# A change to a kernel

A Trainium2 kernel in raw Bass. Each change is traced through the code before it is run; then its result is given, and at the end why.

## The inputs

From the reference program:

~~~python
kernel_name = 'mk_adaln_attn_ffn_d1_seqx_r4_2ea6de'
~~~

The reference program's inputs, by name, type and shape:

~~~text
x: float32 [8, 256, 1024]
itok_B_0_23: int32 [8]
itok_B_3_7: int32 [8]
L0_cond_W: float32 [1024, 1024]
L0_cond_b: float32 [1024]
L0_cond_lora_As: float32 [32, 1024, 16]
L0_cond_lora_Bs: float32 [32, 16, 1024]
L0_attn_w_q: float32 [1024, 1024]
L0_attn_w_k: float32 [1024, 256]
L0_attn_w_v: float32 [1024, 256]
L0_attn_w_o: float32 [1024, 1024]
L0_cond2_weight: float32 [8, 1024, 1024]
L0_ffn_router_w: float32 [4, 1024]
L0_ffn_A: float32 [4, 16, 1024]
L0_ffn_B: float32 [4, 1024, 16]
~~~

## The kernel

This version passes the check below. Parts that the changes do not touch are left out, as marked.

~~~python
from contextlib import ExitStack
import numpy as np
import concourse.bass as bass
from concourse import mybir
P = 128
B, T, D = 8, 256, 1024
KT = D // P
H, G, HD = 32, 8, 32
HG = H // G
NKV = G * HD
NQKV = D + 2 * NKV
R = 16
LORA_SCALE = 2.0
E = 4
ER = E * R
EC = ER + E
FFN_SCALE = 4.0
T2 = 2 * T
PAIRS = B // 2
ATT_SCALE = float(HD) ** -0.5
F32 = mybir.dt.float32
F32R = mybir.dt.float32r
I32 = mybir.dt.int32
# ... lines 24 to 51 stand in the diff
    w_raw = at("w_raw", [P, KT, D], F32, R1)
# ... lines 53 to 62 stand in the diff
    w_landed = [sem(f"w_landed{k}") for k in range(KT)]
    q_landed = [sem(f"q_landed{k}") for k in range(KT)]
# ... lines 65 to 69 left out
    tile_hi, tile_lo = sem("tile_hi"), sem("tile_lo")
    bp_hi_done, bp_done, bp_stored = sem("bp_hi_done"), sem("bp_done"), sem("bp_stored")
# ... lines 72 to 74 left out
    st.b_used, st.bias_done, st.bp_stored, st.brow_stored = b_used, bias_done, bp_stored, brow_stored
    st.tile_lo, st.bp_done, st.brow_done, st.ones_set = tile_lo, bp_done, brow_done, ones_set
    def by_batch(ap):
        return ap.rearrange("p k b r -> p b k r")
    def bank(j, m):
        return (m + 2 * j) % 8
    def sync(sp, ahead):
# ... lines 82 to 92 left out
        for j in range(CHUNKS):
# ... lines 94 to 98 left out
            else:
                ahead(sp)
# ... lines 101 to 107 stand in the diff
        pool.memset(ones[:], 1.0).then_inc(ones_set, 1)
        pool.wait_ge(idx_landed, 32)
        for b in range(B):
            slot = pool.value_load(idx_sb[0:1, b:b + 1], min_val=0, max_val=31)
            pool.dma_start(bt_raw[:, b], lora_BT[bass.ds(slot, 1)].rearrange("s p k r -> p (s k) r")
                           ).then_inc(bt_landed, 16)
    def scalar(act, ahead):
# ... lines 115 to 117 left out
        for k in range(KT):
            split_q(0, k)
            act.wait_ge(w_landed[k], 16)
            nc.scalar.activation(w_hi[:, k], w_raw[:, k], ACT.Copy).then_inc(w_hi_done, 1)
        act.wait_ge(bt_landed, 16 * B)
        nc.scalar.activation(by_batch(bt_hi[:]), bt_raw[:], ACT.Copy).then_inc(bt_hi_done, 1)
# ... lines 124 to 143 stand in the diff
        def split_q(j, k):
            dve.wait_ge(q_hi_done, KT * j + k + 1)
            dve.tensor_tensor(q_lo[:, k], q_raw[:, k], f(q_hi[:, k]), ALU.subtract).then_inc(q_lo_done, 1)
# ... lines 147 to 166 left out
        dve.tensor_tensor(by_batch(bt_lo[:]), bt_raw[:], by_batch(f(bt_hi[:])), ALU.subtract).then_inc(bt_lo_done, 1)
        dve.wait_ge(id_landed, 16)
        for j in range(CHUNKS):
            accumulate(j)
            if j == CHUNKS - 1:
# ... lines 172 to 187 stand in the diff
    def tensor(pe):
        def first_row_tile():
            for i, (w, q) in enumerate(((w_hi, q_hi), (w_hi, q_lo), (w_lo, q_hi))):
# ... lines 191 to 199 left out
        for j in range(CHUNKS):
# ... lines 201 to 225 left out
            for k in range(KT):
                for i, (b, q) in enumerate(((bt_hi, q_hi), (bt_hi, q_lo), (bt_lo, q_hi))):
                    mm = pe.matmul(psF[:, bank(j, 0)], b[:, k].rearrange("p b r -> p (b r)"), q[:, k],
# ... lines 229 to 232 left out
            pe.wait_ge(tile_lo, KT * j + 2)
            pe.wait_ge(acc_done, 2 * KT * (j + 1))
            pe.matmul(psF[0:2, bank(j, 1)], ones[:, 0:2], acc[:], start=True, stop=True).then_inc(bias_done, 1)
# ... lines 236 to 262 stand in the diff
    for w in WORK[n % STEPS][part] if n < N else []:
        p = n // STEPS + (w[0] == "+")
        u, _, ks = w.lstrip("+").partition(":")
        first, end = (int(v) for v in ks.split("-")) if ks else (0, KT)
        if p < PAIRS:
# ... lines 268 to 283 stand in the diff
    QS = 3
    st = Stage()
# ... lines 286 to 300 stand in the diff
    psP = ctx.enter_context(nc.psum_tensor("psP", [P, 2, 512], F32))
    psS = ctx.enter_context(nc.psum_tensor("psS", [P, 2, 512], F32))
    psT = ctx.enter_context(nc.psum_tensor("psT", [P, 2, 512], F32))
    psO = ctx.enter_context(nc.psum_tensor("psO", [P, 2, T], F32))
    psM = ctx.enter_context(nc.psum_tensor("psM", [P, 512], F32))
    x_landed = [sem(f"x_landed{k}") for k in range(KT)]
# ... lines 307 to 313 stand in the diff
    q_dup = [sem(f"q_dup{j}") for j in range(QS)]
    s_done, s_max = sem("s_done"), sem("s_max")
# ... lines 316 to 319 left out
    sum_done, pv_done, o_copied = sem("sum_done"), sem("pv_done"), sem("o_copied")
    den_landed, rden_done, rden_stored = sem("den_landed"), sem("rden_done"), sem("rden_stored")
    o_stored = [sem(f"o_stored{i}") for i in range(2)]
    st.proj_done, st.proj_act, st.proj_dve, st.s_max = proj_done, proj_act, proj_dve, s_max
    st.exp_done, st.pv_done, st.o_copied, st.o_stored = exp_done, pv_done, o_copied, o_stored
# ... lines 325 to 327 left out
    def where(n):
        s = n % STEPS
# ... lines 330 to 335 stand in the diff
        for i in range(2):
            sp.wait_ge(o_stored[i], 32 * G * (p + 1))
# ... lines 338 to 354 left out
    def split_x_hi(act, p, k):
        act.wait_ge(x_landed[k], 16 * (p + 1))
        nc.scalar.activation(x[:, k, 0], x_raw[:, k, 1], ACT.Copy).then_inc(x_hi_done, 1)
    def split_x_lo(dve, p, k):
        dve.wait_ge(x_hi_done, KT * p + k + 1)
# ... lines 360 to 375 stand in the diff
            load_x(sp, 0, k)
# ... lines 377 to 385 left out
            split_a_lo(dve, 0)
# ... lines 387 to 400 stand in the diff
            elif u[0] == "k":
                sp.dma_start(f(k_stack[32:64, :, 4 * j:4 * j + 4]),
                             f(k_stack[0:32, :, 4 * j:4 * j + 4])).then_inc(k_dup[j], 16)
        def step(n):
# ... lines 405 to 409 left out
            if 1 <= n <= N:
                _, _, c, slot = where(n - 1)
                sp.wait_ge(rows_done, n)
                for part in range(2):
                    sp.dma_start(f(q_stack[96 + part:97 + part, slot, c].rearrange("p h t -> p (h t)")),
                                 nmax_rows[8 * part:8 * part + 8, (n - 1) % 2]).then_inc(rows_landed[(n - 1) % 2], 16)
# ... lines 416 to 422 stand in the diff
                sp.wait_ge(o_copied, n - 2)
                o, b = o_sb[(n - 3) % 2], 2 * po + co
                sp.dma_start(oT[b, :, go], o[:, 0]).then_inc(o_stored[(n - 3) % 2], 16)
                sp.dma_start(den_scratch[b, :, go], o[0:P:HD, 1]).then_inc(o_stored[(n - 3) % 2], 16)
            if p and n < N and s == 5:
# ... lines 428 to 434 stand in the diff
            ahead.sync(sp, n)
        sp.wait_ge(before.bp_stored, 32 * CHUNKS)
        sp.wait_ge(before.brow_stored, 16 * CHUNKS)
# ... lines 438 to 442 left out
    def gpsimd(pool):
        def load_a(p):
            for c in range(2):
                slot = pool.value_load(idx_sb[0:1, 2 * p + c:2 * p + c + 1], min_val=0, max_val=31)
                pool.dma_start(a_raw[:, c], lora_A[bass.ds(slot, 1)].rearrange("s p k r -> p (s k) r")
# ... lines 448 to 454 stand in the diff
        pool.wait_ge(before.bias_done, CHUNKS)
        pool.memset(f(k_stack[96:98]), 1.0).then_inc(filled, 1)
# ... lines 457 to 463 stand in the diff
                if n and hp == 0:
                    pool.wait_ge(pv_done, n)
                heads = slice(hp * T2, (hp + 1) * T2)
# ... lines 467 to 479 stand in the diff
                ins = nc.scalar.activation(to(h), both(psP[32 * h:32 * h + 32, bank(p, u)]), ACT.Copy)
                if h == 1:
                    ins.then_inc(half_hi, 1)
            ins.then_inc(proj_act, 1)
# ... lines 484 to 487 left out
        def copy_q(p, g):
            slot, read_by = (G * p + g) % QS, 2 * (G * p + g - QS) + 1
            if read_by >= 0:
                act.wait_ge(st_done, TILES * (read_by + 1))
            copy_heads(p, f"q{g}", lambda h: q_stack[0:32, slot, :, h])
# ... lines 493 to 506 stand in the diff
            if i == 0 and n:
                act.wait_ge(pv_done, n)
            nc.scalar.activation(probs[:, i % 2, (i // 2) * 512:(i // 2 + 1) * 512], psT[:, i % 2],
                                 ACT.Exp, scale=ATT_SCALE).then_inc(exp_done, 1)
# ... lines 511 to 515 left out
        def step(n):
            p, s = n // STEPS, n % STEPS
            more = n < N and p + 1 < PAIRS
            if 1 <= n <= N:
                act.wait_ge(turned, n)
                nc.scalar.activation(nmax_rows[:, (n - 1) % 2], psM[0:16, 0:P], ACT.Copy).then_inc(rows_done, 1)
            if 2 <= n <= N + 1:
                exp(n - 2, 0)
# ... lines 524 to 533 stand in the diff
                exp(n - 2, 3)
# ... lines 535 to 548 stand in the diff
    def vector(dve):
# ... lines 550 to 568 stand in the diff
                slot = (G * p + j) % QS
                lows(p, u, lambda h: q_stack[32:64, slot, :, h], lambda h: q_stack[0:32, slot, :, h])
        def maxima(n, i):
            hp, qt = i // 2, i % 2
            dve.wait_ge(s_done, TILES * n + i + 1)
            dve.tensor_reduce(nmax[:, n % 2, 2 * hp:2 * hp + 2, qt], psS[:, i % 2].rearrange("p (h k) -> p h k", h=2),
                              AX.X, ALU.max, negate=True).then_inc(s_max, 1)
        def split_maxima(n):
# ... lines 577 to 580 left out
            dve.tensor_tensor(nmax_parts[:, n % 2, 8:16], flat, f(nmax_parts[:, n % 2, 0:8]),
                              ALU.subtract).then_inc(nmax_lo, 1)
        def step(n):
            p, s = n // STEPS, n % STEPS
            more = n < N and p + 1 < PAIRS
            if n < N:
# ... lines 587 to 596 stand in the diff
                maxima(n, 2)
                maxima(n, 3)
                split_maxima(n)
            if p and n < N and s == 6:
# ... lines 601 to 614 stand in the diff
    def tensor(pe):
# ... lines 616 to 646 stand in the diff
            i = BLOCKS.index(u)
            out = psP[:, bank(p, u)]
            for k in range(first, end):
                for n_, (w, part) in enumerate(((0, 0), (0, 1), (1, 0))):
                    mm = pe.matmul(out, wq[:, i, w, k * P:(k + 1) * P], x[:, k, part],
                                   start=(k == 0 and n_ == 0), stop=False)
                if u == "q7":
                    mm.then_inc(x_used, 1)
            if end == KT:
# ... lines 656 to 686 stand in the diff
            if n or i >= 2:
                pe.wait_ge(s_max, TILES * n + i - 1)
            for j in range(2):
                mm = pe.matmul(psS[:, i % 2, j * T:(j + 1) * T], q_stack[0:96, slot, c, 2 * hp + j, qt * P:(qt + 1) * P],
                               k_stack[0:96, c, g], start=True, stop=True)
            mm.then_inc(s_done, 1)
        def scores_t(n, i):
            p, g, c, slot = where(n)
            hp, kt = i // 2, i % 2
# ... lines 696 to 702 left out
        def outputs(n):
            p, g, c, _ = where(n)
            pe.wait_ge(exp_done, TILES * (n + 1))
# ... lines 706 to 715 stand in the diff
                mm = pe.matmul(psO[HD * h:HD * h + HD, 1], ones[:], p_sum[:, h * T:(h + 1) * T], start=True, stop=True)
            mm.then_inc(pv_done, 1)
# ... lines 718 to 722 left out
        def step(n):
# ... lines 724 to 737 left out
            run_work(n, 1)
# ... lines 739 to 748 stand in the diff
    st.sync, st.gpsimd, st.scalar, st.vector, st.tensor = sync, gpsimd, scalar, vector, tensor
    st.load_den, st.invert, st.store_rden = load_den, invert, store_rden
    return st
def finish_stage(nc, sem, at, ctx, wq, id_sb, idx_sb, before, ahead, xT, oT, rden_scratch, Wo, cond2, RA, ffn_B, outT):
    RAW, SPLIT = 4, 2
    ROWS_AT = [[0], [1], [2], [3], [4], [5], [6, 7], []]
    YT = KT // 2
    CH = 11
# ... lines 757 to 773 stand in the diff
    fb_stack = at("fb_stack", [P, D], F32R, R2 + 40960)
    g_t = at("g_t", [P, KT, EC], F32, R2 + 45056)
    mid = at("mid", [P, 2, EC], F32, R2 + 47232)
    shift, gate, losses = (at(name, [P, 2, E], F32, R2 + 51040 + 32 * i) for i, name in enumerate(("shift", "gate", "losses")))
# ... lines 778 to 784 left out
    psY = ctx.enter_context(nc.psum_tensor("psY", [P, 2, 512], F32))
    psX = ctx.enter_context(nc.psum_tensor("psX", [P, 2, 512], F32))
# ... lines 787 to 793 left out
    cond_hi_done, cond_lo_done, cond_used = sem("cond_hi_done"), sem("cond_lo_done"), sem("cond_used")
# ... lines 795 to 802 left out
    gated_hi_done, gated_lo_done = sem("gated_hi_done"), sem("gated_lo_done")
# ... lines 804 to 814 stand in the diff
        sp.wait_ge(before.rden_stored, 16 * (n // 2 + 1))
        for h in range(HG):
            sp.dma_start(rden_land(n % 2)[HD * h:HD * h + HD], rden_scratch[n, h:h + 1].to_broadcast([HD, G, T])
                         ).then_inc(o_landed[n % 2], 16)
        sp.dma_start(o_land(n % 2), oT[n]).then_inc(o_landed[n % 2], 16)
    def load_x(sp, n):
        sp.dma_start(x_sb[:, n % 2], xT[n]).then_inc(x_landed[n % 2], 16)
    def ahead_sync(sp, n):
        s = n - LAST
        for k in WO_LOAD.get(s, ()):
# ... lines 825 to 831 stand in the diff
        if s == 11:
            sp.wait_ge(before.x_used, KT * (PAIRS - 1) + 4)
# ... lines 834 to 840 left out
    def sync(sp):
# ... lines 842 to 860 left out
        store(B - 1)
        sp.wait_ge(stored, 16 * YT * B)
    def load_cond(pool, n, ks):
        slot = pool.value_load(idx_sb[0:1, n:n + 1], min_val=0, max_val=7)
# ... lines 865 to 871 stand in the diff
            load_cond(pool, n, range(RAW, KT) if n == 0 else range(KT))
# ... lines 873 to 882 left out
    def residual(dve, n, m):
# ... lines 884 to 887 left out
        dve.tensor_tensor(x_sb[:, c, m], x_sb[:, c, m], psW[:, m % 2, 0:T], ALU.add).then_inc(x2_done, 1)
    def w_o_tile(pe, n, m, ks):
        out = psW[:, m % 2, 0:T]
        if ks[0] == 0:
# ... lines 892 to 899 stand in the diff
            for i, (w, o) in enumerate(((0, 0), (0, 1), (1, 0))):
                mm = pe.matmul(out, wq[:, k, w, m * P:(m + 1) * P], o_part(n % 2, o)[:, k],
                               start=(k == 0 and i == 0), stop=(k == KT - 1 and i == 2))
        if ks[-1] == KT - 1:
            mm.then_inc(wo_done, 1)
    def cond_row_hi(act, r):
# ... lines 906 to 915 stand in the diff
        pe.wait_ge(cond_lo_done, r + 1)
        if k == 0:
            if n == 0:
                pe.wait_ge(ra_lo_done, 1)
# ... lines 920 to 926 stand in the diff
                               start=(k == 0 and i == 0), stop=(k == KT - 1 and i == 2))
        mm.then_inc(cond_used, 1)
# ... lines 929 to 1167 left out
    ahead.sync, ahead.gpsimd, ahead.scalar, ahead.vector = ahead_sync, ahead_gpsimd, ahead_scalar, ahead_vector
    ahead.tensor = ahead_tensor
# ... lines 1170 to 1172 left out
def build(nc, a, outT):
# ... lines 1174 to 1176 left out
    b_scratch = nc.dram_tensor("b_scratch", (2, P, NQKV), F32).ap()
    bb_scratch = nc.dram_tensor("bb_scratch", (2, NQKV), F32).ap()
    with ExitStack() as outer:
        def sem(name):
# ... lines 1181 to 1186 stand in the diff
        nmax = at("nmax", [P, 2, HG, 2], F32, SMALL + 736)
# ... lines 1188 to 1197 stand in the diff
                                  a["RA"], a["ffn_B"], outT)
# ... lines 1199 to 1234 left out
        "xT": tiles(np.swapaxes(x, 1, 2)),
# ... lines 1236 to 1239 left out
        "lora_A": tiles(np.asarray(L0_cond_lora_As)),
        "lora_BT": tiles(np.swapaxes(np.asarray(L0_cond_lora_Bs), 1, 2)),
# ... lines 1242 to 1259 left out
~~~

## The check

Each version is built for the chip and then run in the instruction-level simulator with its race detector on. The run must end, and the outputs must be finite and agree with the reference within bounds. A version can fail by a data race, a semaphore race, a deadlock, NaN or inf, wrong values, a read of memory that it has not written, or a refusal by the build. The simulator fills memory that was never written with NaN and refuses most reads of bytes that still belong to an earlier tile. The race detector takes semaphore waits and drains, with what follows from them, as order. Queue order serves between TensorE's matmuls and transposes, except in the row-tile case below; on another engine it does not order a compute instruction's write after an earlier compute instruction's read, whatever the distance. It also counts as data races, when nothing orders them, two engines on one PSUM bank and 32-partition quadrant, reads included; two matmuls from different row tiles of one tiling mode into one bank and quadrant; and two Pool instructions in which different Q7 cores both read or both write the same 16 partitions, the cores being counted from each operand's start partition. A wait on an engine's compute instruction covers its earlier compute instructions. Most reads of SBUF or PSUM bytes last written under another tensor's name are refused, padding included.

## Change 1, to the kernel above

~~~diff
--- before.py
+++ after.py
@@ -24,28 +24,33 @@
 ACT = mybir.ActivationFunctionType
 ALU = mybir.AluOpType
 AX = mybir.AxisListType
-BLOCKS = ["k0", "q0", "q1", "q2", "v0", "v1", "q3", "k1", "q4", "q5", "q6", "q7"]
+BLOCKS = ["k0", "q0", "q1", "q2", "q3", "k1", "q4", "q5", "q6", "q7", "v0", "v1"]
 NB = len(BLOCKS)
 CHUNKS = 3
 CB = NB // CHUNKS
+VB = BLOCKS.index("v0")
+VC = NKV + 4 * R
+V0 = 2 * R
 def columns(block):
     kind, j = block[0], int(block[1])
     return {"q": 0, "k": D, "v": D + NKV}[kind] + j * P
 def f(ap):
     return ap.bitcast(F32)
 BASE = 16512
-WQ = BASE
-SMALL = WQ + NB * 2 * D * 4
-R0 = SMALL + 1024
+SMALL = BASE
+WQ = SMALL + 1024
+VW = WQ + VB * 2 * D * 4
+E0 = WQ + NB * 2 * D * 4
+R0 = E0 + KT * 4 * R * 4
 R1 = R0 + 32768
-R2 = R1 + 22528
+R2 = R1 + 19968
 class Stage:
     pass
 def placer(nc):
     def at(name, shape, dt, offset):
         return nc.alloc_sbuf_tensor_at(name, shape, dt, offset=offset)
     return at
-def fold_stage(nc, sem, at, ctx, wq, id_sb, idx_sb, ones, W, Wqkv, bias, lora_BT, ident, idx, idx2_sb, idx2,
+def fold_stage(nc, sem, at, ctx, wq, v_hi, v_lo, id_sb, idx_sb, ones, W, Wqkv, bias, lora_BT, ident, idx, idx2_sb, idx2,
                b_scratch, bb_scratch):
     st = Stage()
     w_hi, w_lo = at("w_hi", [P, KT, D], F32R, R0), at("w_lo", [P, KT, D], F32R, R1)
@@ -53,10 +58,11 @@
     q_hi, q_lo = at("q_hi", [P, KT, 512], F32R, R1 + 32768), at("q_lo", [P, KT, 512], F32R, R1 + 49152)
     q_raw = at("q_raw", [P, KT, 512], F32, R1 + 49152)
     bt_hi, bt_lo = at("bt_hi", [P, KT, B, R], F32R, R1 + 65536), at("bt_lo", [P, KT, B, R], F32R, R1 + 69632)
-    bt_raw = at("bt_raw", [P, B, KT, R], F32, R1 + 73728)
-    bp = at("bp", [P, 2, 512], F32R, R1 + 73728)
-    acc = at("acc", [P, 512], F32, R1 + 77824)
-    brow = at("brow", [2, 512], F32R, R1 + 77824)
+    bt_raw = at("bt_raw", [P, B, KT, R], F32, WQ + 8 * 2 * D * 4)
+    bp_early, bp_last = at("bp_early", [P, 2, 512], F32R, WQ + 9 * 2 * D * 4), at("bp_last", [P, 2, 512], F32R, R1 + 61440)
+    bp = [bp_early, bp_early, bp_last]
+    acc = at("acc", [P, 512], F32, R1 + 73728)
+    brow = at("brow", [2, 512], F32R, R1 + 73728)
     bias_sb = at("bias_sb", [P, KT], F32, SMALL + 576)
     psF = ctx.enter_context(nc.psum_tensor("psF", [P, 8, 512], F32))
     idx_landed, id_landed, bias_landed = sem("idx_landed"), sem("id_landed"), sem("bias_landed")
@@ -101,7 +107,7 @@
             cols = slice(j * 512, (j + 1) * 512)
             sp.wait_ge(bp_done, j + 1)
             for part in range(2):
-                sp.dma_start(b_scratch[part, :, cols], f(bp[:, part])).then_inc(bp_stored, 16)
+                sp.dma_start(b_scratch[part, :, cols], f(bp[j][:, part])).then_inc(bp_stored, 16)
             sp.wait_ge(brow_done, j + 1)
             sp.dma_start(bb_scratch[:, cols], f(brow[:])).then_inc(brow_stored, 16)
     def gpsimd(pool):
@@ -124,20 +130,24 @@
         for j in range(CHUNKS):
             if j == CHUNKS - 1:
                 ahead(act, False)
+                act.wait_ge(bp_stored, 32 * j)
             for m in range(KT):
                 act.wait_ge(tile_done, KT * j + m + 1)
-                nc.scalar.activation(wq[:, CB * j:CB * (j + 1), 0, m * P:(m + 1) * P],
-                                     psF[:, bank(j, m)].rearrange("p (u c) -> p u c", u=CB),
-                                     ACT.Copy).then_inc(tile_hi, 1)
+                units = range(CB * j, CB * (j + 1))[:VB - CB * j]
+                ins = nc.scalar.activation(wq[:, units[0]:units[-1] + 1, 0, m * P:(m + 1) * P],
+                                           psF[:, bank(j, m), 0:P * len(units)].rearrange("p (u c) -> p u c", c=P), ACT.Copy)
+                if j == CHUNKS - 1:
+                    ins = nc.scalar.activation(v_hi[:, m, V0:V0 + NKV], psF[:, bank(j, m), P * len(units):512], ACT.Copy)
+                ins.then_inc(tile_hi, 1)
             if j + 1 < CHUNKS:
                 for k in range(KT):
                     split_q(j + 1, k)
             else:
                 ahead(act, True)
             act.wait_ge(b_used, KT * (j + 1))
-            if j:
-                act.wait_ge(bp_stored, 32 * j)
-            nc.scalar.activation(bp[:, 0], psF[:, bank(j, 0)], ACT.Copy).then_inc(bp_hi_done, 1)
+            if j == 1:
+                act.wait_ge(bp_stored, 32)
+            nc.scalar.activation(bp[j][:, 0], psF[:, bank(j, 0)], ACT.Copy).then_inc(bp_hi_done, 1)
             act.wait_ge(bias_done, j + 1)
             nc.scalar.activation(brow[:], psF[0:2, bank(j, 1)], ACT.Copy).then_inc(brow_hi_done, 1)
     def vector(dve, ahead):
@@ -172,16 +182,22 @@
                 ahead(dve, False)
             for m in range(KT):
                 dve.wait_ge(tile_hi, KT * j + m + 1)
-                units, cols = slice(CB * j, CB * (j + 1)), slice(m * P, (m + 1) * P)
-                dve.tensor_tensor(wq[:, units, 1, cols], psF[:, bank(j, m)].rearrange("p (u c) -> p u c", u=CB),
-                                  f(wq[:, units, 0, cols]), ALU.subtract).then_inc(tile_lo, 1)
+                units, cols = range(CB * j, CB * (j + 1))[:VB - CB * j], slice(m * P, (m + 1) * P)
+                u = slice(units[0], units[-1] + 1)
+                ins = dve.tensor_tensor(wq[:, u, 1, cols],
+                                        psF[:, bank(j, m), 0:P * len(units)].rearrange("p (u c) -> p u c", c=P),
+                                        f(wq[:, u, 0, cols]), ALU.subtract)
+                if j == CHUNKS - 1:
+                    ins = dve.tensor_tensor(v_lo[:, m], psF[:, bank(j, m), P * len(units):512],
+                                            f(v_hi[:, m, V0:V0 + NKV]), ALU.subtract)
+                ins.then_inc(tile_lo, 1)
             if j + 1 < CHUNKS:
                 for k in range(KT):
                     split_q(j + 1, k)
             else:
                 ahead(dve, True)
             dve.wait_ge(bp_hi_done, j + 1)
-            dve.tensor_tensor(bp[:, 1], psF[:, bank(j, 0)], f(bp[:, 0]), ALU.subtract).then_inc(bp_done, 1)
+            dve.tensor_tensor(bp[j][:, 1], psF[:, bank(j, 0)], f(bp[j][:, 0]), ALU.subtract).then_inc(bp_done, 1)
             dve.wait_ge(brow_hi_done, j + 1)
             dve.scalar_tensor_tensor(brow[:], f(brow[:]), id_sb[0:2, 1:2], psF[0:2, bank(j, 1)],
                                      ALU.mult, ALU.subtract).then_inc(brow_done, 1)
@@ -236,27 +252,28 @@
     st.sync, st.gpsimd, st.scalar, st.vector, st.tensor = sync, gpsimd, scalar, vector, tensor
     return st
 WORK = [
-    (["v0"], ["q2:0-4"]),
-    (["q2:4-6"], ["q2:6-8"]),
-    (["v1"], ["v2"]),
-    (["v3"], ["q3:0-4"]),
-    (["q3:4-8"], ["k1:0-4"]),
-    (["k1:4-8"], ["q4:0-3"]),
+    (["r0", "r1"], ["q2:0-3"]),
+    (["q2:3-6"], ["q2:6-8"]),
+    (["q3:0-2"], ["q3:2-5"]),
+    (["q3:5-8"], ["k1:0-2"]),
+    (["k1:2-4"], ["k1:4-6"]),
+    (["k1:6-8"], ["q4:0-3"]),
     (["q4:3-6"], ["q4:6-8"]),
     (["q5:0-3"], ["q5:3-5"]),
-    (["q5:5-8"], ["q6:0-3"]),
-    (["q6:3-6"], []),
-    (["q6:6-8"], ["q7:0-3"]),
-    (["q7:3-6"], []),
+    (["q5:5-8"], ["q6:0-2"]),
+    (["q6:2-4"], ["q6:4-6"]),
+    (["q6:6-8"], ["q7:0-2"]),
+    (["q7:2-4"], ["q7:4-6"]),
     (["q7:6-8"], []),
-    (["+u:0-4"], ["+u:4-8"]),
-    (["+k0"], ["+q0"]),
-    (["+q1:0-4"], ["+q1:4-8"]),
+    (["+v0:0-4", "+v1:0-4"], ["+v0:4-8", "+v1:4-8"]),
+    (["+v2", "+v3"], ["+t", "+k0"]),
+    (["+q0"], ["+q1"]),
 ]
-SEQ = ["u", "k0", "q0", "q1", "v0", "q2", "v1", "v2", "v3", "q3", "k1", "q4", "q5", "q6", "q7"]
+SEQ = ["v0", "v1", "v2", "v3", "t", "k0", "q0", "q1", "r0", "r1", "q2", "q3", "k1", "q4", "q5", "q6", "q7"]
 NS = len(SEQ)
-SEQ_DVE = [u for u in SEQ if u[0] != "v"]
-ND = len(SEQ_DVE)
+SEQ_ACT = [u for u in SEQ if u[0] != "r"]
+NA = len(SEQ_ACT)
+SEQ_QK = [u for u in SEQ if u[0] in "qk"]
 STEPS = 2 * G
 N = PAIRS * STEPS
 def work(n, part):
@@ -268,16 +285,11 @@
             yield p, u, first, end
 def finished(n, part):
     return [(p, u) for p, u, _, end in work(n, part) if end == KT]
-def evacuated(n, part):
-    if part:
-        return finished(n, 1)
-    late = [(p, u) for p, u in finished(n - 1, 0) if u == "v0"] if n else []
-    return late + [(p, u) for p, u in finished(n, 0) if u != "v0"]
 def unit(p, u):
     return NS * p + SEQ.index(u)
-def dve_unit(p, u):
-    return ND * p + SEQ_DVE.index(u)
-def attend_stage(nc, sem, at, ctx, wq, id_sb, idx_sb, ones, nmax, nmax_parts, before, ahead, xT, lora_A, b_scratch,
+def act_unit(p, u):
+    return NA * p + SEQ_ACT.index(u)
+def attend_stage(nc, sem, at, ctx, wq, v_hi, v_lo, id_sb, idx_sb, ones, nmax, nmax_parts, before, ahead, xT, lora_A, b_scratch,
                  bb_scratch, oT, den_scratch, rden_scratch):
     KK = 2
     TILES = 4
@@ -286,15 +298,14 @@
     x = at("x_hl", [P, KT, 2, T2], F32R, R0)
     x_raw = at("x_raw", [P, KT, 2, T2], F32, R0)
     p_sum = at("p_sum", [P, HG * T], F32, R1)
-    a_stack = at("a_stack", [P, 2, KT, 4 * R], F32R, R1 + 8192)
-    u_t = at("u_t", [32, T2], F32, R1 + 12288)
-    a_raw = at("a_raw", [P, 2, KT, R], F32, R1 + 12288)
-    u_stack = at("u_stack", [98, T2], F32R, R1 + 14336)
-    b_stack = at("b_stack", [98, NQKV], F32R, R1 + 16384)
+    u_stack = at("u_stack", [98, T2], F32R, R1 + 10240)
+    b_stack = at("b_stack", [98, NQKV], F32R, R1 + 12288)
+    a_raw = at("a_raw", [P, 2, KT, R], F32, R1 + 18432)
+    u_tok = at("u_tok", [P, TILES, 2, R], F32, R1 + 19456)
     k_stack = at("k_stack", [98, 2, G, T], F32R, R2)
     q_stack = at("q_stack", [98, QS, 2, HG, T], F32R, R2 + 16384)
     probs = at("probs", [P, KK, HG * T], F32, R2 + 40960)
-    v_sb = at("v_sb", [P, 2, KK, G, HD], F32, R2 + 49152)
+    v_sb = [at("v_sb0", [P, 2, KK, G, HD], F32, R1 + 6144), at("v_sb1", [P, 2, KK, G, HD], F32, R2 + 49152)]
     nmax_rows = at("nmax_rows", [16, 2, P], F32, R2 + 53248)
     o_sb = [at("o_sb0", [P, 2, T], F32, R1 + 4096), at("o_sb1", [P, 2, T], F32, R2 + 54272)]
     den_sb, rden_sb = at("den_sb", [P, P], F32, R2 + 56320), at("rden_sb", [P, P], F32, R2 + 56832)
@@ -307,7 +318,7 @@
     x_hi_done, x_lo_done, x_used = sem("x_hi_done"), sem("x_lo_done"), sem("x_used")
     a_landed, a_hi_done, a_lo_done = sem("a_landed"), sem("a_hi_done"), sem("a_lo_done")
     filled, b_landed = sem("filled"), sem("b_landed")
-    u_hi_done, u_dup_done, u_lo_done = sem("u_hi_done"), sem("u_dup_done"), sem("u_lo_done")
+    u_hi_done = sem("u_hi_done")
     proj_done, proj_act, proj_dve = sem("proj_done"), sem("proj_act"), sem("proj_dve")
     half_hi = sem("half_hi")
     k_dup = [sem(f"k_dup{j}") for j in range(2)]
@@ -330,6 +341,9 @@
         return n // STEPS, s // 2, s % 2, (n // 2) % QS
     def bank(p, u):
         return unit(p, u) % 2
+    def factor(c, low):
+        i = (NKV + V0 + low * R) if c == 0 else (1 - low) * R
+        return slice(i, i + R)
     def pair_rows(scratch, p):
         return scratch[2 * p:2 * p + 2].rearrange("b h g t -> (b h g t)").rearrange("(p i) -> p i", i=P)
     def load_den(sp, p):
@@ -360,16 +374,15 @@
         dve.tensor_tensor(x[:, k, 1], x_raw[:, k, 1], f(x[:, k, 0]), ALU.subtract).then_inc(x_lo_done, 1)
     def split_a_hi(act, p):
         act.wait_ge(a_landed, 32 * (p + 1))
-        if p == 0:
-            act.wait_ge(filled, 1)
+        if p:
+            act.wait_ge(proj_done, unit(p - 1, "v3") + 1)
         for c in range(2):
-            ins = nc.scalar.activation(a_stack[:, c, :, c * R:(c + 1) * R], a_raw[:, c], ACT.Copy)
+            ins = nc.scalar.activation(v_hi[:, :, factor(c, 0)], a_raw[:, c], ACT.Copy)
         ins.then_inc(a_hi_done, 1)
     def split_a_lo(dve, p):
         dve.wait_ge(a_hi_done, p + 1)
         for c in range(2):
-            ins = dve.tensor_tensor(a_stack[:, c, :, (2 + c) * R:(3 + c) * R], a_raw[:, c],
-                                    f(a_stack[:, c, :, c * R:(c + 1) * R]), ALU.subtract)
+            ins = dve.tensor_tensor(v_hi[:, :, factor(c, 1)], a_raw[:, c], f(v_hi[:, :, factor(c, 0)]), ALU.subtract)
         ins.then_inc(a_lo_done, 1)
     def ahead_sync(sp):
         for k in range(KT):
@@ -387,14 +400,14 @@
     def sync(sp):
         def load_b(p):
             if p:
-                sp.wait_ge(proj_done, unit(p, "u"))
+                sp.wait_ge(proj_done, unit(p, "v0"))
             for part, row in ((0, 0), (1, 32), (0, 64)):
                 sp.dma_start(f(b_stack[row:row + 32]), b_scratch[part, 32 * p:32 * p + 32]).then_inc(b_landed, 16)
             sp.dma_start(f(b_stack[96:98]), bb_scratch).then_inc(b_landed, 16)
         def double(p, u):
             j = int(u[1:] or 0)
             if u[0] in "qk":
-                sp.wait_ge(proj_act, unit(p, u) + 1)
+                sp.wait_ge(proj_act, act_unit(p, u) + 1)
             if u[0] == "q":
                 slot = (G * p + j) % QS
                 sp.dma_start(f(q_stack[64:96, slot]), f(q_stack[0:32, slot])).then_inc(q_dup[slot], 16)
@@ -416,7 +429,7 @@
             if more and s == 11:
                 for k in range(3, 6):
                     load_x(sp, p + 1, k)
-            for unit_ in evacuated(n, 0):
+            for unit_ in finished(n, 0):
                 double(*unit_)
             if n >= 3:
                 po, go, co, _ = where(n - 3)
@@ -428,7 +441,7 @@
                 load_den(sp, p - 1)
             if p and n < N and s == 7:
                 store_rden(sp, p - 1)
-            for unit_ in evacuated(n, 1):
+            for unit_ in finished(n, 1):
                 double(*unit_)
             if more and s == 13:
                 load_b(p + 1)
@@ -448,7 +461,7 @@
                                ).then_inc(a_landed, 16)
         pool.wait_ge(before.w_used, 6)
         load_a(0)
-        pool.memset(f(a_stack[:]), 0.0).then_inc(filled, 1)
+        pool.memset(u_tok[:], 0.0).then_inc(filled, 1)
         pool.wait_ge(filled, 1)
         pool.memset(f(u_stack[96:98]), -1.0).then_inc(filled, 1)
         pool.wait_ge(filled, 2)
@@ -457,7 +470,7 @@
         for n in range(N):
             p, s = n // STEPS, n % STEPS
             if s == 1 and p + 1 < PAIRS:
-                pool.wait_ge(u_lo_done, p + 1)
+                pool.wait_ge(a_lo_done, p + 1)
                 load_a(p + 1)
             for hp in range(2):
                 pool.wait_ge(exp_done, TILES * n + 2 * hp + 2)
@@ -467,13 +480,10 @@
                 pool.tensor_tensor(p_sum[:, heads], probs[:, 0, heads], probs[:, 1, heads], ALU.add).then_inc(sum_done, 1)
             ahead.gpsimd(pool, n + 2)
     def scalar(act):
-        def copy_u(p):
-            act.wait_ge(proj_done, unit(p, "u") + 1)
-            nc.scalar.activation(u_t[:], psP[32:64, bank(p, "u")], ACT.Copy).then_inc(proj_act, 1)
-            act.wait_ge(proj_dve, dve_unit(p, "u") + 1)
-            nc.scalar.activation(u_stack[0:32], u_t[:], ACT.Copy, scale=LORA_SCALE).then_inc(u_hi_done, 1)
-            act.wait_ge(u_hi_done, p + 1)
-            nc.scalar.activation(u_stack[32:64], f(u_stack[0:32]), ACT.Copy).then_inc(u_dup_done, 1)
+        def copy_t(p):
+            act.wait_ge(proj_done, unit(p, "t") + 1)
+            nc.scalar.activation(u_stack[0:32], psP[0:32, bank(p, "t")], ACT.Copy, scale=LORA_SCALE).then_inc(u_hi_done, 1)
+            nc.scalar.activation(u_stack[32:64], psP[0:32, bank(p, "t")], ACT.Copy, scale=LORA_SCALE).then_inc(proj_act, 1)
         def copy_heads(p, u, to):
             act.wait_ge(proj_done, unit(p, u) + 1)
             for h in range(HG):
@@ -493,14 +503,15 @@
         def copy_v(p, t):
             c = t // 2
             act.wait_ge(proj_done, unit(p, f"v{t}") + 1)
-            if p:
-                act.wait_ge(pv_done, STEPS * p + c - 1)
-            nc.scalar.activation(v_sb[:, c, t % 2], psP[:, bank(p, f"v{t}"), 0:NKV].rearrange("p (g d) -> p g d", g=G),
+            if p >= 2:
+                act.wait_ge(pv_done, STEPS * (p - 1))
+            nc.scalar.activation(v_sb[p % 2][:, c, t % 2],
+                                 psP[:, bank(p, f"v{t}"), c * V0:c * V0 + NKV].rearrange("p (g d) -> p g d", g=G),
                                  ACT.Copy).then_inc(proj_act, 1)
         def evacuate(p, u):
-            if u == "u":
-                copy_u(p)
-            else:
+            if u == "t":
+                copy_t(p)
+            elif u[0] != "r":
                 {"k": copy_k, "q": copy_q, "v": copy_v}[u[0]](p, int(u[1]))
         def exp(n, i):
             act.wait_ge(st_done, TILES * n + i + 1)
@@ -524,10 +535,10 @@
                 exp(n - 2, 1)
             if n >= 3:
                 copy_o(n - 3)
-            for unit_ in evacuated(n, 0):
+            for unit_ in finished(n, 0):
                 evacuate(*unit_)
-            for unit_ in evacuated(n, 1):
-                if unit_[1][0] == "v":
+            for unit_ in finished(n, 1):
+                if unit_[1][0] in "vt":
                     evacuate(*unit_)
             if 2 <= n <= N + 1:
                 exp(n - 2, 2)
@@ -535,14 +546,14 @@
             if more and s == 9:
                 split_a_hi(act, p + 1)
             if more:
-                for k in {11: range(0, 6), 12: range(6, KT)}.get(s, ()):
+                for k in {11: range(0, 3), 12: range(3, KT)}.get(s, ()):
                     split_x_hi(act, p + 1, k)
-            for unit_ in evacuated(n, 1):
-                if unit_[1][0] != "v":
+            for unit_ in finished(n, 1):
+                if unit_[1][0] not in "vt":
                     evacuate(*unit_)
             ahead.scalar(act, n)
         act.wait_ge(filled, 3)
-        for u in ("u", "k0", "q0", "q1"):
+        for u in ("v0", "v1", "v2", "v3", "t", "k0", "q0", "q1"):
             evacuate(0, u)
         for n in range(N + 3):
             step(n)
@@ -550,19 +561,29 @@
         def lows(p, u, to, hi):
             for h in range(HG):
                 if h == 0:
-                    dve.wait_ge(half_hi, 10 * p + [v for v in SEQ if v[0] in "qk"].index(u) + 1)
+                    dve.wait_ge(half_hi, len(SEQ_QK) * p + SEQ_QK.index(u) + 1)
                 if h == 2:
-                    dve.wait_ge(proj_act, unit(p, u) + 1)
+                    dve.wait_ge(proj_act, act_unit(p, u) + 1)
                 ins = dve.tensor_tensor(to(h), both(psP[32 * h:32 * h + 32, bank(p, u)]), f(hi(h)), ALU.subtract)
             ins.then_inc(proj_dve, 1)
         def evacuate(p, u):
             j = int(u[1:] or 0)
-            if u == "u":
-                dve.wait_ge(proj_act, unit(p, "u") + 1)
-                dve.tensor_tensor(u_t[:], psP[0:32, bank(p, "u")], u_t[:], ALU.add).then_inc(proj_dve, 1)
+            if u[0] == "v":
+                c, rows = j // 2, NKV * (1 - j // 2)
+                dve.wait_ge(proj_done, unit(p, u) + 1)
+                if p and j == 0:
+                    dve.wait_ge(proj_done, unit(p - 1, "t") + 1)
+                dve.tensor_reduce(u_tok[:, j, c], psP[:, bank(p, u), rows:rows + 2 * R].rearrange("p (h r) -> p r h", h=2),
+                                  AX.X, ALU.add).then_inc(proj_dve, 1)
+            elif u == "t":
                 dve.wait_ge(u_hi_done, p + 1)
-                dve.scalar_tensor_tensor(u_stack[64:96], u_t[:], LORA_SCALE, f(u_stack[0:32]),
-                                         ALU.mult, ALU.subtract).then_inc(u_lo_done, 1)
+                dve.scalar_tensor_tensor(u_stack[64:96], psP[0:32, bank(p, u)], LORA_SCALE, f(u_stack[0:32]),
+                                         ALU.mult, ALU.subtract).then_inc(proj_dve, 1)
+            elif u[0] == "r":
+                values = v_sb[p % 2][:, j].rearrange("p k g d -> p (k g d)")
+                dve.wait_ge(proj_done, unit(p, u) + 1)
+                dve.wait_ge(proj_act, act_unit(p, f"v{2 * j + 1}") + 1)
+                dve.tensor_tensor(values, values, psP[:, bank(p, u)], ALU.add).then_inc(proj_dve, 1)
             elif u[0] == "k":
                 lows(p, u, lambda i: k_stack[64:96, :, 4 * j + i], lambda i: k_stack[0:32, :, 4 * j + i])
             elif u[0] == "q":
@@ -587,10 +608,13 @@
                 maxima(n, 0)
                 maxima(n, 1)
             if more:
-                for k in {12: range(0, 6), 13: range(6, KT)}.get(s, ()):
+                for k in {12: range(0, 3), 13: range(3, KT)}.get(s, ()):
                     split_x_lo(dve, p + 1, k)
-            for unit_ in evacuated(n - 1, 1) if n else [(0, "q1")]:
-                if unit_[1] != "u":
+            for unit_ in finished(n - 1, 1) if n else [(0, "q1")]:
+                if unit_[1][0] in "qk":
+                    evacuate(*unit_)
+            for unit_ in finished(n, 0):
+                if unit_[1][0] not in "qk":
                     evacuate(*unit_)
             ahead.vector(dve, n, 0)
             if n < N:
@@ -601,14 +625,15 @@
                 invert(dve, p - 1)
             if more and s == 9:
                 split_a_lo(dve, p + 1)
-            for unit_ in evacuated(n, 0):
-                evacuate(*unit_)
-            for unit_ in evacuated(n, 1):
-                if unit_[1] == "u":
+            for unit_ in finished(n, 0):
+                if unit_[1][0] in "qk":
+                    evacuate(*unit_)
+            for unit_ in finished(n, 1):
+                if unit_[1][0] not in "qk":
                     evacuate(*unit_)
             ahead.vector(dve, n, 1)
         dve.wait_ge(filled, 3)
-        for u in ("u", "k0", "q0"):
+        for u in ("v0", "v1", "v2", "v3", "t", "k0", "q0"):
             evacuate(0, u)
         for n in range(N + 3):
             step(n)
@@ -616,31 +641,23 @@
         def free(p, u):
             i = unit(p, u) - 2
             if i >= 0:
-                pe.wait_ge(proj_act, i + 1)
                 q, v = i // NS, SEQ[i % NS]
-                if v in SEQ_DVE:
-                    pe.wait_ge(proj_dve, dve_unit(q, v) + 1)
+                if v in SEQ_ACT:
+                    pe.wait_ge(proj_act, act_unit(q, v) + 1)
+                pe.wait_ge(proj_dve, i + 1)
             else:
                 pe.wait_ge(before.tile_lo, CHUNKS * KT)
-        def project_u(p, first, end):
-            if first == 0:
-                free(p, "u")
-                pe.wait_ge(a_lo_done, p + 1)
-            out = psP[0:64, bank(p, "u")]
-            for k in range(first, end):
-                pe.wait_ge(x_lo_done, KT * p + k + 1)
-                for c in range(2):
-                    cols = slice(c * T, (c + 1) * T)
-                    pe.matmul(out[:, cols], a_stack[:, c, k], x[:, k, 0, cols], start=(k == 0 and c == 0), stop=False,
-                              skip_group_check=True)
-                    mm = pe.matmul(out[0:32, cols], a_stack[:, c, k, 0:32], x[:, k, 1, cols], start=False,
-                                   stop=(k == KT - 1), skip_group_check=True)
-            if end == KT:
-                mm.then_inc(proj_done, 1)
+        def turn_rows(p):
+            free(p, "t")
+            pe.wait_ge(proj_dve, unit(p, "v3") + 1)
+            for t in range(TILES):
+                mm = pe.transpose(psP[0:32, bank(p, "t"), t * P:(t + 1) * P],
+                                  u_tok[:, t].rearrange("p c r -> p (c r)"), id_sb[:])
+            mm.then_inc(proj_done, 1)
         def low_rank_ready(p):
             pe.wait_ge(b_landed, 64 * (p + 1))
-            pe.wait_ge(u_dup_done, p + 1)
-            pe.wait_ge(u_lo_done, p + 1)
+            pe.wait_ge(proj_act, act_unit(p, "t") + 1)
+            pe.wait_ge(proj_dve, unit(p, "t") + 1)
         def project(p, u, first, end):
             if first == 0:
                 free(p, u)
@@ -656,31 +673,53 @@
                 if u == "k0":
                     low_rank_ready(p)
                 pe.matmul(out, b_stack[:, i * P:(i + 1) * P], u_stack[:], start=False, stop=True).then_inc(proj_done, 1)
-        def project_v(p, t):
-            free(p, f"v{t}")
-            i = BLOCKS.index("v0")
-            out, toks = psP[:, bank(p, f"v{t}"), 0:NKV], slice(t * P, (t + 1) * P)
-            for k in range(KT):
-                for n_, (w, part) in enumerate(((0, 0), (0, 1), (1, 0))):
-                    pe.matmul(out, x[:, k, part, toks], wq[:, i:i + 2, w, k * P:(k + 1) * P],
-                              start=(k == 0 and n_ == 0), stop=False)
-            pe.matmul(out, u_stack[:, toks], b_stack[:, i * P:(i + 2) * P], start=False, stop=True).then_inc(proj_done, 1)
+        def project_v(p, t, first, end):
+            c, toks = t // 2, slice(t * P, (t + 1) * P)
+            if first == 0:
+                free(p, f"v{t}")
+                if t == 0:
+                    pe.wait_ge(a_lo_done, p + 1)
+            out = psP[:, bank(p, f"v{t}")]
+            hi_rows, lo_rows, lo_out = ((slice(V0, VC), slice(V0, VC - R), slice(0, NKV + R)) if c == 0 else
+                                        (slice(0, VC - V0), slice(R, VC - V0), slice(R, NKV + V0)))
+            for k in range(first, end):
+                if t == 0:
+                    pe.wait_ge(x_lo_done, KT * p + k + 1)
+                pe.matmul(out[:, 0:NKV + V0], x[:, k, 0, toks], v_hi[:, k, hi_rows], start=(k == 0), stop=False,
+                          skip_group_check=True)
+                pe.matmul(out[:, lo_out], x[:, k, 1, toks], v_hi[:, k, lo_rows], start=False, stop=False,
+                          skip_group_check=True)
+                mm = pe.matmul(out[:, c * V0:c * V0 + NKV], x[:, k, 0, toks], v_lo[:, k], start=False, stop=(k == KT - 1),
+                               skip_group_check=True)
+            if end == KT:
+                mm.then_inc(proj_done, 1)
+        def low_rank_v(p, c):
+            free(p, f"r{c}")
+            for t in range(2):
+                toks = slice(c * T + t * P, c * T + (t + 1) * P)
+                mm = pe.matmul(psP[:, bank(p, f"r{c}"), t * NKV:(t + 1) * NKV], u_stack[:, toks],
+                               b_stack[:, VB * P:(VB + 2) * P], start=True, stop=True)
+            mm.then_inc(proj_done, 1)
         def run_work(n, part):
             for p, u, first, end in work(n, part):
-                if u == "u":
-                    project_u(p, first, end)
-                elif u[0] == "v":
-                    project_v(p, int(u[1]))
-                else:
-                    project(p, u, first, end)
+                start_unit(p, u, first, end)
             ahead.tensor(pe, n, part)
+        def start_unit(p, u, first, end):
+            if u == "t":
+                turn_rows(p)
+            elif u[0] == "v":
+                project_v(p, int(u[1]), first, end)
+            elif u[0] == "r":
+                low_rank_v(p, int(u[1]))
+            else:
+                project(p, u, first, end)
         def scores(n, i):
             p, g, c, slot = where(n)
             hp, qt = i // 2, i % 2
             if i == 0:
                 if n == 0:
                     pe.wait_ge(filled, 3)
-                pe.wait_ge(proj_dve, dve_unit(p, f"q{g}") + 1)
+                pe.wait_ge(proj_dve, unit(p, f"q{g}") + 1)
                 pe.wait_ge(q_dup[slot], 16 * ((G * p + g) // QS + 1))
                 if g % 4 == 0:
                     pe.wait_ge(k_dup[g // 4], 16 * (p + 1))
@@ -706,10 +745,10 @@
             if n:
                 pe.wait_ge(o_copied, n)
             if g == 0:
-                pe.wait_ge(proj_act, unit(p, f"v{2 * c + 1}") + 1)
+                pe.wait_ge(proj_dve, unit(p, f"r{c}") + 1)
             for kt in range(KK):
                 for h in range(HG):
-                    pe.matmul(psO[HD * h:HD * h + HD, 0], v_sb[:, c, kt, g], probs[:, kt, h * T:(h + 1) * T],
+                    pe.matmul(psO[HD * h:HD * h + HD, 0], v_sb[p % 2][:, c, kt, g], probs[:, kt, h * T:(h + 1) * T],
                               start=(kt == 0), stop=(kt == KK - 1))
             pe.wait_ge(sum_done, 2 * (n + 1))
             for h in range(HG):
@@ -739,10 +778,8 @@
             if 2 <= n <= N + 1:
                 scores_t(n - 2, 2)
                 scores_t(n - 2, 3)
-        project_u(0, 0, KT)
-        project(0, "k0", 0, KT)
-        project(0, "q0", 0, KT)
-        project(0, "q1", 0, KT)
+        for u in ("v0", "v1", "v2", "v3", "t", "k0", "q0", "q1"):
+            start_unit(0, u, 0, KT)
         for n in range(N + 3):
             step(n)
     st.ahead_sync, st.ahead_scalar, st.ahead_vector = ahead_sync, ahead_scalar, ahead_vector
@@ -757,17 +794,19 @@
     LAST = N - STEPS
     ROWS_SPLIT = {15: [0, 1], 16: [2], 17: [3, 4], 18: [5]}
     ROWS_MULT = {(16, 1): 0, (17, 0): 1, (17, 1): 2, (18, 0): 3, (18, 1): 4}
-    WO_LOAD = {1: [0], 2: [1], 3: [2], 4: [3], 5: [4, 5], 6: [6], 7: [7]}
-    WO_FREE = ["q1", "q1", "q1", "q2", "v3", "v3", "q3", "k1"]
+    WO_LOAD = {1: [0], 2: [1], 3: [2], 4: [3], 5: [4], 6: [5], 7: [6], 8: [7]}
+    WO_FREE = ["q1", "q1", "q1", "q2", "q3", "k1", "q4", "q5"]
     WO_SPLIT = {3 + k: k for k in range(KT)}
     FIRST_TILES = {(12 + (m + 1) // 2, (m + 1) % 2): m for m in range(KT)}
     st = Stage()
     wo_raw = at("wo_raw", [P, KT, 2, D], F32, WQ)
     o_raw = at("o_raw", [P, 2, 2, KT, T], F32, WQ + KT * 2 * D * 4)
-    ra_raw = at("ra_raw", [P, KT, EC], F32, R0)
-    ra_hi, ra_lo = at("ra_hi", [P, KT, EC], F32R, R0 + 2176), at("ra_lo", [P, KT, EC], F32R, R0 + 4352)
+    ra_raw = at("ra_raw", [P, KT, EC], F32, R0 + 28672)
+    ra_hi, ra_lo = at("ra_hi", [P, KT, EC], F32R, E0 + 4096), at("ra_lo", [P, KT, EC], F32R, E0 + 6272)
     x_sb = at("x_sb", [P, 2, KT, T], F32, R0 + 8192)
-    cond_raw, cond_lo = at("cond_raw", [P, RAW, D], F32, R1 + 6144), at("cond_lo", [P, RAW, D], F32R, R1 + 6144)
+    cond_at = [R1 + 6144, R1 + 10240, R1 + 14336, E0]
+    cond_raw = [at(f"cond_raw{i}", [P, D], F32, offset) for i, offset in enumerate(cond_at)]
+    cond_lo = [at(f"cond_lo{i}", [P, D], F32R, offset) for i, offset in enumerate(cond_at)]
     cond_hi = at("cond_hi", [P, SPLIT, D], F32R, R0 + 24576)
     g_sb = at("g_sb", [EC, D], F32, R2 + 32768)
     fb_raw = at("fb_raw", [P, D], F32, R2 + 36864)
@@ -804,11 +843,11 @@
     y_done, y_added = sem("y_done"), sem("y_added")
     stored = sem("stored")
     def o_part(c, part):
-        return wq[:, 8 + 2 * c + part].rearrange("p w (k t) -> p (w k) t", t=T)
+        return wq[:, VB - 2 * c + part].rearrange("p w (k t) -> p (w k) t", t=T)
     def o_land(c):
-        return o_raw[:, c, 1]
+        return o_raw[:, 1 - c, 1]
     def rden_land(c):
-        return o_raw[:, c, 0]
+        return o_raw[:, 1 - c, 0]
     def load_o(sp, n):
         if n >= 2:
             sp.wait_ge(wo_done, KT * (n - 1))
@@ -825,7 +864,7 @@
             sp.wait_ge(before.proj_done, unit(PAIRS - 1, WO_FREE[k]) + 1)
             sp.dma_start(wo_raw[:, k, 1], Wo[k * P:(k + 1) * P]).then_inc(wo_landed[k], 16)
         if s == 8:
-            sp.wait_ge(before.proj_done, unit(PAIRS - 1, "q5") + 1)
+            sp.wait_ge(before.proj_done, unit(PAIRS - 1, "v3") + 1)
             for i in range(2):
                 sp.wait_ge(before.o_stored[i], 32 * G)
             load_o(sp, 0)
@@ -865,7 +904,7 @@
         for k in ks:
             if KT * n + k >= RAW:
                 pool.wait_ge(cond_used, KT * n + k - RAW + 1)
-            pool.dma_start(cond_raw[:, k % RAW], cond2[bass.ds(slot, 1), k].rearrange("s p d -> (s p) d")
+            pool.dma_start(cond_raw[k % RAW][:], cond2[bass.ds(slot, 1), k].rearrange("s p d -> (s p) d")
                            ).then_inc(cond_landed[k % RAW], 16)
     def gpsimd(pool):
         for n in range(B):
@@ -892,8 +931,8 @@
             if n == 0 and m < 2:
                 pe.wait_ge(wo_lo_done, KT)
                 pe.wait_ge(o_lo_done, 1)
-                pe.wait_ge(before.proj_act, PAIRS * NS - 1 + m)
-                pe.wait_ge(before.proj_dve, PAIRS * ND - 1 + m)
+                pe.wait_ge(before.proj_act, PAIRS * NA - 1 + m)
+                pe.wait_ge(before.proj_dve, PAIRS * NS - 1 + m)
             else:
                 pe.wait_ge(x2_done, KT * n + m - 1)
         for k in ks:
@@ -906,10 +945,10 @@
         act.wait_ge(cond_landed[r % RAW], 16 * (r // RAW + 1))
         if r >= SPLIT:
             act.wait_ge(cond_used, r - SPLIT + 1)
-        nc.scalar.activation(cond_hi[:, r % SPLIT], cond_raw[:, r % RAW], ACT.Copy).then_inc(cond_hi_done, 1)
+        nc.scalar.activation(cond_hi[:, r % SPLIT], cond_raw[r % RAW][:], ACT.Copy).then_inc(cond_hi_done, 1)
     def cond_row_lo(dve, r):
         dve.wait_ge(cond_hi_done, r + 1)
-        dve.tensor_tensor(cond_lo[:, r % RAW], cond_raw[:, r % RAW], f(cond_hi[:, r % SPLIT]),
+        dve.tensor_tensor(cond_lo[r % RAW][:], cond_raw[r % RAW][:], f(cond_hi[:, r % SPLIT]),
                           ALU.subtract).then_inc(cond_lo_done, 1)
     def cond_row(pe, n, k):
         r = KT * n + k
@@ -920,7 +959,7 @@
                 pe.wait_ge(before.s_max, 4 * N)
             else:
                 pe.wait_ge(g_copied, n)
-        for i, (a, w) in enumerate(((ra_hi, cond_hi[:, r % SPLIT]), (ra_hi, cond_lo[:, r % RAW]),
+        for i, (a, w) in enumerate(((ra_hi, cond_hi[:, r % SPLIT]), (ra_hi, cond_lo[r % RAW]),
                                     (ra_lo, cond_hi[:, r % SPLIT]))):
             for half in range(2):
                 mm = pe.matmul(psG[0:EC, half], a[:, k], w[:, half * 512:(half + 1) * 512],
@@ -1181,6 +1220,7 @@
             return outer.enter_context(nc.semaphore(name))
         at = placer(nc)
         wq = at("wq", [P, NB, 2, D], F32R, WQ)
+        v_hi, v_lo = at("v_hi", [P, KT, VC], F32R, VW), at("v_lo", [P, KT, NKV], F32R, VW + KT * VC * 4)
         id_sb = at("id_sb", [P, P], F32, SMALL)
         idx_a, idx_c = at("idx_a", [1, B], I32, SMALL + 512), at("idx_c", [1, B], I32, SMALL + 544)
         ones = at("ones", [P, HD], F32, SMALL + 608)
@@ -1188,10 +1228,10 @@
         nmax_parts = at("nmax_parts", [P, 2, 2 * HG * 2], F32R, SMALL + 800)
         ahead = Stage()
         with ExitStack() as ctx:
-            fold = fold_stage(nc, sem, at, ctx, wq, id_sb, idx_a, ones, a["W"], a["Wqkv"], a["bias"], a["lora_BT"],
+            fold = fold_stage(nc, sem, at, ctx, wq, v_hi, v_lo, id_sb, idx_a, ones, a["W"], a["Wqkv"], a["bias"], a["lora_BT"],
                               a["ident"], a["itok_A"], idx_c, a["itok_C"], b_scratch, bb_scratch)
         with ExitStack() as ctx:
-            attend = attend_stage(nc, sem, at, ctx, wq, id_sb, idx_a, ones, nmax, nmax_parts, fold, ahead, a["xT"],
+            attend = attend_stage(nc, sem, at, ctx, wq, v_hi, v_lo, id_sb, idx_a, ones, nmax, nmax_parts, fold, ahead, a["xT"],
                                   a["lora_A"], b_scratch, bb_scratch, oT, den_scratch, rden_scratch)
         with ExitStack() as ctx:
             finish = finish_stage(nc, sem, at, ctx, wq, id_sb, idx_c, attend, ahead, a["xT"], oT, rden_scratch, a["Wo"], a["cond2"],
~~~

### Trace

1. Hunks in order.
- Constants: BLOCKS puts v0 and v1 last. VB=10, VC=320, V0=32, VW and E0 are new, and SMALL, WQ, R0, R1 and R2 move.
- Fold allocations: bt_raw moves to wq unit 8, bp_early to unit 9, bp_last to R1+61440, and acc/brow to R1+73728.
- Fold sync, scalar and vector: bp[j] is indexed, and chunk 2 sends columns 256:512 to v_hi/v_lo.
- WORK/SEQ: v0..v3, t, r0 and r1 replace u. `evacuated` goes, and act_unit replaces dve_unit.
- Attend allocations: a_stack and u_t go; u_tok and two v_sb buffers come.
- split_a: writes factor columns of v_hi.
- Sync and pool: waits are renamed, and u_tok is memset.
- Scalar: copy_t, copy_v with column offsets, and reordered evacuation.
- Vector: evacuations for v, t and r.
- Tensor: project_v by k ranges, turn_rows, low_rank_v, free.
- Finish: WO_FREE, o_raw order, ra and cond placement, o_part.
- Build: v_hi and v_lo are created and passed.

2. Space. SMALL=16512, WQ=17536, VW=17536+81920=99456, E0=115840, R0=117888, R1=150656, R2=170624. v_hi is 8·320·4=10240 and v_lo is 8192, so they end at 117888, exactly R0. In fold, brow/acc ends at R1+75776=226432. In attend, rden_sb ends at R2+57344=227968. Both lie under 224 KiB = 229376. u_tok ends at R1+19456+512=R2, so nothing spills.

3. Does fold overwrite live bytes? bt_raw (unit 8) is read by the hi and lo splits before the DVE's chunk 0 tile work, and chunk 2's writes follow tile_done. bp_early (unit 9, part 0) is read by DMA until bp_stored 64; `act.wait_ge(bp_stored, 32 * j)` at j=2 comes before the tile writes. bp_last covers q_lo k=6,7. It is written after b_used 24, so chunk 2's q reads by the B matmuls are finished. This place holds.

4. Unit slices at `range(CB * j, CB * (j + 1))[:VB - CB * j]`: j=0 gives 0..3, j=1 gives 4..7, j=2 gives 8,9. The remaining 256 psF columns go to v_hi[:, m, 32:288]. Shapes agree.

5. project_v columns. For c=0, the hi slice 32:320 is 288 wide into out 0:288, the lo slice 32:304 is 272 wide into 0:272, and v_lo goes into 0:256. For c=1, 0:288 goes into 0:288, 16:288 into 16:288, and v_lo into 32:288. factor(0,hi)=288, factor(0,lo)=304, factor(1,hi)=16, factor(1,lo)=0. The DVE reads 256:288 for c=0 and 0:32 for c=1. One start at k=0 clears the whole bank, and the later matmuls add. Values agree.

6. Who reads psP after a v unit? ScalarE: `act.wait_ge(proj_done, unit(p, f"v{t}") + 1)` and, for p>=2, a pv_done wait; then an activation on `psP[:, bank(p, f"v{t}"), c * V0:c * V0 + NKV]`. VectorE: `dve.wait_ge(proj_done, unit(p, u) + 1)` and, for p and j==0, proj_done of the previous t; then a tensor_reduce on `psP[:, bank(p, u), rows:rows + 2 * R]`. psP is [P, 2, 512] fp32, so one index of dim 1 is one 2 KiB bank, and both reads span all four quadrants. Does anything put one after the other?
   - Prologue, p=0, v0: unit 0, bank 0. ScalarE needs filled 3 and proj_done 1, and VectorE needs filled 3 and proj_done 1. Neither waits on the other's proj_act or proj_dve. The disjoint columns (0:256 against 256:288) do not separate banks.
   - v1: bank 1, both wait for proj_done 2. Again there is no cross wait.
   - v2: bank 0, proj_done 3. The PE's free(v2) waited on both v0 evacuations, which orders v0 against v2, not the two readers of v2.
   - Middle, p=1, v0: unit 17, bank 1, made at step 13. ScalarE evacuates in its finished(n,1) loop for "vt", VectorE at the end of its step after maxima 2 and 3. VectorE's explicit waits here cover only PE work.
   - Last, p=3, v3: the same lines.
   The Trainium skill's page on PSUM says two engines on one bank and quadrant collide, reads against reads included and disjoint columns too. The check counts this as a data race, so the suspicion stands.

7. The t unit. copy_t issues one activation on psP[0:32] with `.then_inc(u_hi_done, 1)`, then a second on the same psP[0:32] with `.then_inc(proj_act, 1)`. VectorE waits only `dve.wait_ge(u_hi_done, p + 1)` and then reads psP[0:32] of that bank. For p=0, u_hi_done=1 fires after the first activation, so the second one and the DVE read share bank 0, quadrant 0, unordered. By contrast `lows` waits for half_hi and then for proj_act, staying in quadrants that ScalarE has left.

8. The r units: only VectorE reads psP, and its v_sb operand waits for proj_act of v1 or v3. That closes the ordering.

9. Deadlock candidates. At step 14, part 1, k0's last matmul waits for proj_dve of t, which VectorE does after maxima(14,3). After `run_work(n, 1)` only scores_t 2 and 3 follow in the step, so the scores come before it and the wait is met. r1 in part 0 of step 16 waits for q1's DVE evacuation, which follows maxima(16,1). Whether scores 0 and 1 precede run_work(n, 0) is in left-out lines, so this is not decided here.

10. Other places. u_tok reuse is closed by proj_done of t(p-1). Factor columns are rewritten after v3 of the previous pair, and `a_lo_done` gates v0. load_a(p+1) waits for a_lo_done. o_part(0) uses units 10,11 and o_part(1) uses 8,9, matching o_land. ra_raw now sits on x k=7; its load gate is in left-out lines.

11. Weighing. The engines' two reads of a v bank lack an order from the first projected unit on, and t repeats the fault. The operands looked legal and the prologue has no cycle, so the detector should meet the v0 bank conflict early. Possible faults in unseen lines rank below it. The forecast is a data race on psP.

Verdict before the run: it fails with a data race (chance of passing: 5 in 100).

### Result

The version failed with a data race.

~~~text
PsumBankConflict: PSUM bank conflict (core 0): DVE READ(psP) and the earlier Activation READ(psP) both use PSUM bank 0, partitions 0-31, and nothing orders them: the earlier instruction is Activation instruction #82 and engine DVE is only synchronized with Activation instructions through #81.
Prior Instruction I-2117 : ACT Activation wait:S[proj_done]>=1 out=[dt.float32@v_sb0_82_set:[[1024, 128], [1, 256]]] in=[dt.float32@psP_set:[[1024, 128], [1, 256]], 0, 1, 0] func=ActivationFunctionType.Copy  update:S[proj_act]++1
Current Instruction I-3910 : DVE TensorReduce wait:S[proj_done]>=1 out=[dt.float32@u_tok_78_set:[[128, 128], [1, 16]]] in=[dt.float32@psP_set+256:[[1024, 128], [1, 16], [16, 2]]] op=AluOpType.add axis=AxisListType.X  update:S[proj_dve]++1
~~~

## Trying a fix

Steps 6 and 7 found this: Activation instruction #82 is v0's copy, and the DVE reduction waits only for `proj_done` 1, so it knows Activation through #81. VectorE must wait for `proj_act` of each v unit, and of t after both copies.

~~~diff
--- before.py
+++ after.py
@@ -571,5 +571,5 @@
             if u[0] == "v":
                 c, rows = j // 2, NKV * (1 - j // 2)
-                dve.wait_ge(proj_done, unit(p, u) + 1)
+                dve.wait_ge(proj_act, act_unit(p, u) + 1)
                 if p and j == 0:
                     dve.wait_ge(proj_done, unit(p - 1, "t") + 1)
@@ -577,5 +577,5 @@
                                   AX.X, ALU.add).then_inc(proj_dve, 1)
             elif u == "t":
-                dve.wait_ge(u_hi_done, p + 1)
+                dve.wait_ge(proj_act, act_unit(p, u) + 1)
                 dve.scalar_tensor_tensor(u_stack[64:96], psP[0:32, bank(p, u)], LORA_SCALE, f(u_stack[0:32]),
                                          ALU.mult, ALU.subtract).then_inc(proj_dve, 1)
~~~

Each `proj_act` increment follows the unit's last ScalarE read and, through it, `proj_done`, so both bank pairs are ordered. The counts follow `SEQ_ACT`. The new risk is a cycle at step 14, but ScalarE copies v2, v3 and t without needing `maxima` 2 or 3 of that step, and the PE's scores likely precede its second work part. A hidden fault in the moved finish buffers, such as `ra_raw`, weighs more. Chance of passing: 72 in 100.

The patched version passed the check.

The run confirms that both waits clear the detector without deadlock; the patched version was not run on a chip. It tested them together, so t's hunk is not proven alone. The patch cures by real order. "VectorE must wait" is too strong for a v unit: a wait of ScalarE's copy for VectorE's reduction would order that pair as well. `u_hi_done` keeps no printed waiter. The forecast guessed at the PE's left-out order and at `ra_raw`.

## Why change 1 failed

The deciding rule is the Trainium skill's on PSUM: two engines on one bank and quadrant collide, disjoint columns and reads against reads included. Before the change only ScalarE read a v unit's bank, and VectorE read the u unit's after `proj_act` of u. On a chip, overlapping accesses do the harm: the skill page reports `PSUM_COLLISION`, status 1004 and mostly wrong data for colliding readers. This kernel on a chip: not run.

The trace in hindsight. The forecast was right, and step 6 decided it. One line of step 1 is inexact: v0 to v3 were already in `WORK` and `SEQ`, and only t, r0 and r1 are new; nothing in the forecast rests on it. The result confirms step 6. Step 7's second fault is in the failing code, and the patched version closes it too, but no message names that pair. Steps 9 and 10 left two doubts on left-out lines (scores before `run_work(n, 0)`, the gate on loading `ra_raw`). The patched version keeps that code, and the check found no fault there.

To carry over. When a change lets a second engine access a PSUM bank, check that every two accesses by different engines to the same bank and quadrant are ordered, directly or through other waits; that both readers wait for the matmul does not order them, and disjoint columns or read-only use do not separate them.
